# Batch-0 self-attention: score-bank rotation, a separate PSUM bank for the key rows, the order of steps in the head loop, and PE warm-up matmuls

A Trainium2 kernel in raw Bass, reviewed for correctness before it was run.

## The reference

~~~python
import numpy as np
import jax
import jax.numpy as jnp
def _softmax(x, axis=-1):
    return jax.nn.softmax(x, axis=axis)
def _gelu(x):
    return jax.nn.gelu(x, approximate=True)
def _silu(x):
    return jax.nn.silu(x)
def _sigmoid(x):
    return jax.nn.sigmoid(x)
def _layernorm(x, axis=-1, eps=1e-05):
    m = jnp.mean(x, axis=axis, keepdims=True)
    v = jnp.var(x, axis=axis, keepdims=True)
    return (x - m) / jnp.sqrt(v + eps)
def _scatter_add(tgt, idx, src, axis=0):
    return tgt.at[idx].add(src)
def _segment_sum(src, seg, n):
    return jax.ops.segment_sum(src, seg, n)
kernel_name = 'mk_decoder_postln_d1_seqx_r8_62f0ae'
def setup_inputs(seed: int=0):
    np.random.seed(seed)
    _w = jnp.asarray
    def _rec_inputs():
        import jax
        import jax.numpy as jnp
        _rk = jax.random.key(seed)
        x = -0.0003929 + 0.9999 * jax.random.normal(jax.random.fold_in(_rk, 1), (2, 256, 128), jnp.float32)
        _lenS = 256 - jax.random.randint(jax.random.fold_in(_rk, 7), (2,), 0, max(1, 256 // 4) + 1, jnp.int32)
        _lenS2 = 512 - jax.random.randint(jax.random.fold_in(_rk, 8), (2,), 0, max(1, 512 // 4) + 1, jnp.int32)
        _ctx_1024P = jax.random.normal(jax.random.fold_in(_rk, 11), (2, 16, 128), jnp.float32)
        _ctx_1024c = jax.random.dirichlet(jax.random.fold_in(_rk, 511), 0.3 * jnp.ones((16,), jnp.float32), (2, 512))
        _ctx_1024t = jnp.einsum('bsk,bkd->bsd', _ctx_1024c, _ctx_1024P)
        _ctx_1024t = _ctx_1024t * jax.lax.rsqrt(jnp.mean(jnp.square(_ctx_1024t)) + 1e-12) * 0.953939
        ctx_1024 = 4.13588e-05 + 0.999923 * (_ctx_1024t + 0.3 * jax.random.normal(jax.random.fold_in(_rk, 611), (2, 512, 128), jnp.float32))
        return (x, ctx_1024)
    x, ctx_1024 = _rec_inputs()
    def _L0_attn_setup():
        import jax, jax.numpy as jnp
        import numpy as np
        EPS = 1e-06
        ROPE_BASE = 10000.0
        def _rope(t):
            B, T, H, D = t.shape
            half = D // 2
            inv_freq = 1.0 / ROPE_BASE ** (jnp.arange(0, half, dtype=jnp.float32) * 2.0 / D)
            ang = jnp.arange(T, dtype=jnp.float32)[:, None] * inv_freq[None, :]
            cos = jnp.cos(ang)[None, :, None, :]
            sin = jnp.sin(ang)[None, :, None, :]
            x1, x2 = (t[..., :half], t[..., half:])
            return jnp.concatenate([x1 * cos - x2 * sin, x2 * cos + x1 * sin], axis=-1)
        def _rmsnorm(t, w):
            ms = jnp.mean(t * t, axis=-1, keepdims=True)
            return t * jax.lax.rsqrt(ms + EPS) * w
        key = jax.random.key(seed)
        k1, k2, k3 = jax.random.split(key, 3)
        B, T, C, H = (2, 256, 128, 16)
        D = C // H
        s = 1.0 / np.sqrt(C)
        return {'x': jax.random.normal(k1, (B, T, C), dtype=jnp.float32), 'w_qkv': jax.random.normal(k2, (3 * C, C), dtype=jnp.float32) * s, 'w_out': jax.random.normal(k3, (C, C), dtype=jnp.float32) * s, 'q_norm_w': jnp.ones((D,), dtype=jnp.float32), 'k_norm_w': jnp.ones((D,), dtype=jnp.float32)}
    _L0_attn_all = _L0_attn_setup()
    _L0_attn_in = {k: v for k, v in _L0_attn_all.items() if k in ('w_qkv', 'w_out', 'q_norm_w', 'k_norm_w')}
    del _L0_attn_all
    def _L0_xattn_setup():
        import jax, jax.numpy as jnp
        import numpy as np
        H = 128
        B = 8
        L_CHAR = 256
        L_SUB = 128
        def _linear(x, W, b):
            return jnp.einsum('blh,oh->blo', x, W) + b
        def _interp_linear(x, out_len):
            L_in = x.shape[1]
            pos = (jnp.arange(out_len, dtype=x.dtype) + 0.5) * (L_in / out_len) - 0.5
            pos = jnp.clip(pos, 0.0, L_in - 1)
            lo = jnp.floor(pos).astype(jnp.int32)
            hi = jnp.minimum(lo + 1, L_in - 1)
            w = (pos - lo.astype(x.dtype))[None, :, None]
            return x[:, lo] * (1 - w) + x[:, hi] * w
        key = jax.random.key(seed)
        ks = jax.random.split(key, 18)
        s = 0.02
        inp = {'char_emb': jax.random.normal(ks[0], (B, L_CHAR, H), jnp.float32), 'subword_emb': jax.random.normal(ks[1], (B, L_SUB, H), jnp.float32)}
        names = ['Wq_c', 'Wk_s', 'Wv_s', 'Wq_s', 'Wk_c', 'Wv_c']
        for i, n in enumerate(names):
            inp[n] = jax.random.normal(ks[2 + 2 * i], (H, H), jnp.float32) * s
            inp['b' + n[1:]] = jax.random.normal(ks[3 + 2 * i], (H,), jnp.float32) * s
        inp['Wg'] = jax.random.normal(ks[14], (H, 2 * H), jnp.float32) * s
        inp['bg'] = jax.random.normal(ks[15], (H,), jnp.float32) * s
        return inp
    _L0_xattn_all = _L0_xattn_setup()
    _L0_xattn_in = {k: v for k, v in _L0_xattn_all.items() if k in ('Wq_c', 'bq_c', 'Wk_s', 'bk_s', 'Wv_s', 'bv_s', 'Wq_s', 'bq_s', 'Wk_c', 'bk_c', 'Wv_c', 'bv_c', 'Wg', 'bg')}
    del _L0_xattn_all
    def _L0_ffn_setup():
        import jax, jax.numpy as jnp
        import numpy as np
        B, L, D = (2, 128, 128)
        HID, E, K = (256, 8, 2)
        key = jax.random.key(seed)
        ks = jax.random.split(key, 4)
        std = 0.02
        return {'x': jax.random.normal(ks[0], (B, L, D), dtype=jnp.float32), 'router_scale': jnp.ones((D,), dtype=jnp.float32), 'router_w': jax.random.normal(ks[1], (D, E), dtype=jnp.float32) * std, 'gating_w': jax.random.normal(ks[2], (E, 2, HID, D), dtype=jnp.float32) * std, 'linear_w': jax.random.normal(ks[3], (E, HID, D), dtype=jnp.float32) * std, 'per_expert_scale': jnp.ones((E,), dtype=jnp.float32)}
    _L0_ffn_all = _L0_ffn_setup()
    _L0_ffn_in = {k: v for k, v in _L0_ffn_all.items() if k in ('router_scale', 'router_w', 'gating_w', 'linear_w', 'per_expert_scale')}
    del _L0_ffn_all
    return {'x': x, 'ctx_1024': ctx_1024, 'L0_attn_w_qkv': _L0_attn_in['w_qkv'], 'L0_attn_w_out': _L0_attn_in['w_out'], 'L0_attn_q_norm_w': _L0_attn_in['q_norm_w'], 'L0_attn_k_norm_w': _L0_attn_in['k_norm_w'], 'L0_xattn_Wq_c': _L0_xattn_in['Wq_c'], 'L0_xattn_bq_c': _L0_xattn_in['bq_c'], 'L0_xattn_Wk_s': _L0_xattn_in['Wk_s'], 'L0_xattn_bk_s': _L0_xattn_in['bk_s'], 'L0_xattn_Wv_s': _L0_xattn_in['Wv_s'], 'L0_xattn_bv_s': _L0_xattn_in['bv_s'], 'L0_xattn_Wq_s': _L0_xattn_in['Wq_s'], 'L0_xattn_bq_s': _L0_xattn_in['bq_s'], 'L0_xattn_Wk_c': _L0_xattn_in['Wk_c'], 'L0_xattn_bk_c': _L0_xattn_in['bk_c'], 'L0_xattn_Wv_c': _L0_xattn_in['Wv_c'], 'L0_xattn_bv_c': _L0_xattn_in['bv_c'], 'L0_xattn_Wg': _L0_xattn_in['Wg'], 'L0_xattn_bg': _L0_xattn_in['bg'], 'L0_ffn_router_scale': _L0_ffn_in['router_scale'], 'L0_ffn_router_w': _L0_ffn_in['router_w'], 'L0_ffn_gating_w': _L0_ffn_in['gating_w'], 'L0_ffn_linear_w': _L0_ffn_in['linear_w'], 'L0_ffn_per_expert_scale': _L0_ffn_in['per_expert_scale']}
def reference(x, ctx_1024, L0_attn_w_qkv, L0_attn_w_out, L0_attn_q_norm_w, L0_attn_k_norm_w, L0_xattn_Wq_c, L0_xattn_bq_c, L0_xattn_Wk_s, L0_xattn_bk_s, L0_xattn_Wv_s, L0_xattn_bv_s, L0_xattn_Wq_s, L0_xattn_bq_s, L0_xattn_Wk_c, L0_xattn_bk_c, L0_xattn_Wv_c, L0_xattn_bv_c, L0_xattn_Wg, L0_xattn_bg, L0_ffn_router_scale, L0_ffn_router_w, L0_ffn_gating_w, L0_ffn_linear_w, L0_ffn_per_expert_scale):
    import jax
    import jax.numpy as jnp
    def _L0_attn_ref(x, w_qkv, w_out, q_norm_w, k_norm_w):
        import jax, jax.numpy as jnp
        import numpy as np
        EPS = 1e-06
        ROPE_BASE = 10000.0
        def _rope(t):
            B, T, H, D = t.shape
            half = D // 2
            inv_freq = 1.0 / ROPE_BASE ** (jnp.arange(0, half, dtype=jnp.float32) * 2.0 / D)
            ang = jnp.arange(T, dtype=jnp.float32)[:, None] * inv_freq[None, :]
            cos = jnp.cos(ang)[None, :, None, :]
            sin = jnp.sin(ang)[None, :, None, :]
            x1, x2 = (t[..., :half], t[..., half:])
            return jnp.concatenate([x1 * cos - x2 * sin, x2 * cos + x1 * sin], axis=-1)
        def _rmsnorm(t, w):
            ms = jnp.mean(t * t, axis=-1, keepdims=True)
            return t * jax.lax.rsqrt(ms + EPS) * w
        B, T, C = x.shape
        H = 16
        D = C // H
        qkv = x @ w_qkv.T
        q, k, v = jnp.split(qkv, 3, axis=-1)
        q = q.reshape(B, T, H, D)
        k = k.reshape(B, T, H, D)
        v = v.reshape(B, T, H, D)
        q = _rmsnorm(_rope(q), q_norm_w)
        k = _rmsnorm(_rope(k), k_norm_w)
        scale = 1.0 / np.sqrt(D)
        attn = jnp.einsum('bqhd,bkhd->bhqk', q, k) * scale
        causal = jnp.tril(jnp.ones((T, T), dtype=bool))
        attn = jnp.where(causal[None, None], attn, -jnp.inf)
        attn = jax.nn.softmax(attn, axis=-1)
        out = jnp.einsum('bhqk,bkhd->bqhd', attn, v).reshape(B, T, C)
        return out @ w_out.T
    def _L0_xattn_ref(char_emb, subword_emb, Wq_c, bq_c, Wk_s, bk_s, Wv_s, bv_s, Wq_s, bq_s, Wk_c, bk_c, Wv_c, bv_c, Wg, bg):
        import jax, jax.numpy as jnp
        import numpy as np
        H = 128
        B = 8
        L_CHAR = 256
        L_SUB = 128
        def _linear(x, W, b):
            return jnp.einsum('blh,oh->blo', x, W) + b
        def _interp_linear(x, out_len):
            L_in = x.shape[1]
            pos = (jnp.arange(out_len, dtype=x.dtype) + 0.5) * (L_in / out_len) - 0.5
            pos = jnp.clip(pos, 0.0, L_in - 1)
            lo = jnp.floor(pos).astype(jnp.int32)
            hi = jnp.minimum(lo + 1, L_in - 1)
            w = (pos - lo.astype(x.dtype))[None, :, None]
            return x[:, lo] * (1 - w) + x[:, hi] * w
        h = char_emb.shape[-1]
        scale = 1.0 / jnp.sqrt(jnp.asarray(h, char_emb.dtype))
        Q_char = _linear(char_emb, Wq_c, bq_c)
        K_sub = _linear(subword_emb, Wk_s, bk_s)
        V_sub = _linear(subword_emb, Wv_s, bv_s)
        scores = jnp.einsum('bqh,bkh->bqk', Q_char, K_sub) * scale
        char2sub = jnp.einsum('bqk,bkh->bqh', jax.nn.softmax(scores, axis=-1), V_sub)
        Q_sub = _linear(subword_emb, Wq_s, bq_s)
        K_char = _linear(char_emb, Wk_c, bk_c)
        V_char = _linear(char_emb, Wv_c, bv_c)
        scores2 = jnp.einsum('bqh,bkh->bqk', Q_sub, K_char) * scale
        sub2char = jnp.einsum('bqk,bkh->bqh', jax.nn.softmax(scores2, axis=-1), V_char)
        L_char = char_emb.shape[1]
        if sub2char.shape[1] != L_char:
            sub2char = _interp_linear(sub2char, L_char)
        gate_in = jnp.concatenate([char2sub, sub2char], axis=-1)
        gate = jax.nn.sigmoid(jnp.einsum('blh,oh->blo', gate_in, Wg) + bg)
        return gate * char2sub + (1 - gate) * sub2char
    def _L0_ffn_ref(x, router_scale, router_w, gating_w, linear_w, per_expert_scale):
        import jax, jax.numpy as jnp
        import numpy as np
        B, L, D = (2, 128, 128)
        HID, E, K = (256, 8, 2)
        d = x.shape[-1]
        var = jnp.mean(jnp.square(x), axis=-1, keepdims=True)
        r_in = x * jax.lax.rsqrt(var + 1e-06)
        r_in = r_in * jax.lax.rsqrt(jnp.array(d, dtype=r_in.dtype)) * router_scale
        logits = jnp.dot(r_in, router_w).astype(jnp.float32)
        probs = jax.nn.softmax(logits, axis=-1)
        _, top_k_idx = jax.lax.top_k(logits, K)
        indicator = jax.nn.one_hot(top_k_idx, probs.shape[-1], dtype=probs.dtype)
        gate_weights = indicator.sum(axis=-2) * probs
        renorm = jnp.sum(gate_weights, axis=-1, keepdims=True)
        renorm = jnp.where(renorm > 0.0, renorm, 1.0)
        weights = probs / renorm
        top_k_w = jnp.take_along_axis(weights, top_k_idx, axis=-1)
        combine = jnp.einsum('blke,blk->ble', indicator, top_k_w)
        combine = combine * per_expert_scale
        gate0 = jnp.einsum('bld,ehd->bleh', x, gating_w[:, 0])
        gate1 = jnp.einsum('bld,ehd->bleh', x, gating_w[:, 1])
        act = jax.nn.gelu(gate0) * gate1
        out = jnp.einsum('bleh,ehd,ble->bld', act, linear_w, combine)
        return out.astype(x.dtype)
    x = _layernorm(x + _L0_attn_ref(x, L0_attn_w_qkv, L0_attn_w_out, L0_attn_q_norm_w, L0_attn_k_norm_w), axis=-1)
    x = _layernorm(x + _L0_xattn_ref(x, ctx_1024, L0_xattn_Wq_c, L0_xattn_bq_c, L0_xattn_Wk_s, L0_xattn_bk_s, L0_xattn_Wv_s, L0_xattn_bv_s, L0_xattn_Wq_s, L0_xattn_bq_s, L0_xattn_Wk_c, L0_xattn_bk_c, L0_xattn_Wv_c, L0_xattn_bv_c, L0_xattn_Wg, L0_xattn_bg), axis=-1)
    x = _layernorm(x + _L0_ffn_ref(x, L0_ffn_router_scale, L0_ffn_router_w, L0_ffn_gating_w, L0_ffn_linear_w, L0_ffn_per_expert_scale), axis=-1)
    return x
_drawn_inputs = setup_inputs
def setup_inputs(seed=0):
    import zlib
    import numpy as np
    out = dict(_drawn_inputs(seed))
    spreads = {'L0_attn_q_norm_w': (1.0, 0.2),
     'L0_attn_k_norm_w': (1.0, 0.6),
     'L0_ffn_router_scale': (1.0, 0.6),
     'L0_ffn_per_expert_scale': (1.0, 0.6)}
    factors = {'L0_xattn_Wq_c': 8.0,
     'L0_xattn_bq_c': 8.0,
     'L0_xattn_Wk_s': 8.0,
     'L0_xattn_bk_s': 8.0,
     'L0_xattn_bv_s': 5.371,
     'L0_xattn_Wq_s': 8.0,
     'L0_xattn_bq_s': 8.0,
     'L0_xattn_Wk_c': 8.0,
     'L0_xattn_bk_c': 8.0,
     'L0_xattn_Wv_c': 4.843,
     'L0_xattn_bv_c': 5.506,
     'L0_xattn_Wg': 8.0,
     'L0_xattn_bg': 8.0,
     'L0_ffn_router_w': 8.0,
     'L0_ffn_gating_w': 8.0,
     'L0_ffn_linear_w': 8.0}
    for name, (base, spread) in spreads.items():
        noise = np.random.default_rng([zlib.crc32(name.encode()), seed]).standard_normal(out[name].shape)
        drawn = base * np.exp(spread * noise) if base else spread * noise
        out[name] = jnp.asarray(drawn.astype(out[name].dtype))
    for name, factor in factors.items():
        out[name] = (out[name] * factor).astype(out[name].dtype)
    return out
~~~

## The kernel before

This version passed the check below.

Parts that the change does not touch are left out, as marked.

~~~python
from contextlib import ExitStack
import concourse.bass as bass
from concourse import mybir
F32 = mybir.dt.float32
BF16 = mybir.dt.bfloat16
U16 = mybir.dt.uint16
U32 = mybir.dt.uint32
ALU = mybir.AluOpType
ACT = mybir.ActivationFunctionType
AX = mybir.AxisListType
P = 128
B, T, C = 2, 256, 128
H, D = 16, 8
L = 512
E, HID = 8, 256
N = B * T
NT = N // P
HT = HID // P
M = B * H
BLOCKS = 3
PIECES = 3
LOWEST = -1e30
Q_PIECE = (0, 1, 2, 0, 1, 0)
K_PIECE = (0, 0, 0, 1, 1, 2)
CF = {"ident": (0, 128), "cos": (128, 384), "sin": (384, 640), "mean8": (640, 768), "pair": (768, 832)}
CB = {"ident": (0, 128), "mask": (128, 256), "sel_expert": (256, 256 + E * P),
      "sel_rows": (256 + E * P, 256 + E * P + 12 * P)}
CBW = 256 + E * P + 12 * P
WX = ["Wq_c", "Wk_s", "Wv_s", "Wq_s", "Wk_c", "Wv_c", "Wg_c", "Wg_s"]
SM = {"bq_c": 0, "bk_s": 1, "bv_s": 2, "bq_s": 3, "bk_c": 4, "bv_c": 5, "bg": 6, "q_norm": 7, "k_norm": 8,
      "router_scale": 9, "router_w": 10, "expert_scale": 18}
SMW = 26
def post_norm_decoder(nc, xT, x_tok, ctxT, w_qkv, w_out, w_x, small, gating, linear, const_f, const_b, out):
    ctx = ExitStack()
    def sb(name, shape, dt=F32):
        return ctx.enter_context(nc.sbuf_tensor(name, shape, dt))
    def sem(name):
        return ctx.enter_context(nc.semaphore(name))
    with ctx:
# ... lines 40 to 51 left out
        eps_ln = sb("eps_ln", [P, 1])
        warm = sb("warm", [P, 512], BF16)
        def constf(name):
            return cf[:, CF[name][0]:CF[name][1]]
        def constb(name, rows=P):
            return cb[0:rows, CB[name][0]:CB[name][1]]
        def wx(name):
            return wx_s[:, WX.index(name), :]
        def smcol(name, n=1):
            return sm_s[:, SM[name]:SM[name] + n]
        def diagonal(flat, at):
            return bass.AP(flat.tensor, flat.offset + at, [list(flat.ap[0]), [P + D, H // 2], [1, D]])
        ident = constf("ident")
        identb = constb("ident")
        sel_expert = constb("sel_expert", PIECES * E).rearrange("r (e m) -> r e m", e=E)
        sel_rows = constb("sel_rows").rearrange("r (o i n m) -> r o i n m", o=2, i=2, n=PIECES)
        cos = constf("cos").rearrange("p (o t) -> p o t", o=1)
        sin = constf("sin").rearrange("p (o t) -> p o t", o=1)
        arena = sb("arena", [P, 7 * 2 * N])
        at = [0]
        def later(n):
            at[0] += n
            assert at[0] <= 7 * 2 * N
            return arena[:, at[0] - n:at[0]]
        def early(i):
            return arena[:, i * 2 * N:(i + 1) * 2 * N].rearrange("p (i n) -> p i n", i=2)
        sq, lnms, rstd, rot_c, rot_s, rot, qkn = (early(i) for i in range(7))
        res = sb("res", [P, 2, N])
        piece = sb("piece", [P, 2, PIECES, N], BF16)
        Q6 = sb("Q6", [P, H, N], BF16)
        K6 = sb("K6", [P, H // 2, N], BF16)
        VP = sb("VP", [P, NT, H, P])
        nmax = sb("nmax", [P, M, 2])
# ... lines 85 to 123 left out
        hbg = sb("hbg", [P, 1])
        eg = res[:, 1, :]
        eg1 = later(N)
        gate = later(N)
        rw = sb("rw", [P, E])
        nhalf = sb("nhalf", [P, 2])
        sd2 = sb("sd2", [P, NT])
        ms2 = sb("ms2", [P, NT])
        rr2 = sb("rr2", [P, NT])
        logit = sb("logit", [P, NT, E])
        nml = sb("nml", [P, NT])
        shift = sb("shift", [P, NT, E])
        ex = sb("ex", [P, NT, E])
        beats = sb("beats", [P, NT, E, E])
        ties = sb("ties", [P, NT, E, E])
        rank = sb("rank", [P, NT, E])
        lower = sb("lower", [P, E, E])
        gw = sb("gw", [P, NT, E])
        ren = sb("ren", [P, NT])
        renr = sb("renr", [P, NT])
        cw = sb("cw", [P, NT, E])
        comb = sb("comb", [P, NT, E])
        combr = sb("combr", [P, NT, E])
        combp = sb("combp", [P, NT, PIECES, E], BF16)
        combT = sb("combT", [PIECES * E, N], BF16)
        x2c = Q6[:, :, :].rearrange("p h n -> p (h n)").bitcast(F32).rearrange("p (b e n) -> p b e n", b=B, e=E)
        gl = later(1024).rearrange("p (i n) -> p i n", i=4)
        acts = later(1024).rearrange("p (i n) -> p i n", i=4)
        psum = ctx.enter_context(nc.psum_tensor("psum", [P, 8, 512], F32))
        banks = [psum[:, i, :] for i in range(8)]
        XBANKS = ((6, 0, 1), (7, 2, 3))
        FBANKS = (4, 5, 0)
        SPREAD, DOWN = 6, (1, 2)
        def bk(b, i):
            return banks[XBANKS[b]["ABC".index(i)]]
        def score_bank(m):
            return banks[m % 4 if m < H else 2 + m % 2]
        def trans_bank(m):
            return banks[4 + m % 2]
        qs = nc.dram_tensor("q_pieces", [H, PIECES, D, T], BF16).ap()
        ks = nc.dram_tensor("k_rows", [H, len(K_PIECE), D, T], BF16).ap()
        names = """in_x in_wqkv in_small in_cf in_cb in_ctx in_wx in_xtok in_wout in_gat in_lin
            zeroed_q zeroed_k zeroed_v consts eps
            proj vproj sq_done ms_done rs_done rot_done qkn_done p0 p1 p2 r1d r2d q_saved k_saved q6_in k6_in rows_mm q_rows k_rows vp_done
            ctx_mm ctx_ev s_done max_done exp_done t_mm t_done_v t_done_a pv_done rsum_done attn_done
            wout_done pre_done xn_done x2n_done xt_mm xt_done x2t_mm x2t_done
            qkc_mm qkc_done vc_mm vc_done s1_mm nm1_done exp1_done p1n_done pt1_mm pt1_done
            s2_mm nm2_done exp2_done pair_done pt2_mm pt2_done c2s_mm s2c_mm c2s_done s2c_done gate_mm eg_done gate_read mix_done
            mix_mm rw_done rr2_done logit_mm logit_done ex_done comb_done combT_mm combT_done bc_mm x2c_done warm_ready
            gates_mm gl_done act_done out_mm y_ready stored chain_v chain_a chain_p""".split()
        S = {n: sem(n) for n in names}
        mv_done = [sem("mv_done%d" % i) for i in range(3)]
        rsln_done = [sem("rsln_done%d" % i) for i in range(3)]
        SCALE = float(D) ** -0.5
        XSCALE = float(C) ** -0.5
        def transposed(m):
            return (S["t_done_a"], m // 4 + 1) if m % 4 == 3 else (S["t_done_v"], m - m // 4 + 1)
        block = ctx.enter_context(nc.Block())
        @block.sync
        def _(sp):
            sp.dma_start(xT_s[:, :], xT).then_inc(S["in_x"], 16)
            sp.dma_start(cf[:, :], const_f).then_inc(S["in_cf"], 16)
            sp.dma_start(ctxT_s[:, :], ctxT).then_inc(S["in_ctx"], 16)
            sp.dma_start(cb[:, :].bitcast(U16), const_b).then_inc(S["in_cb"], 16)
            late = slice(T, 2 * T)
            for n, (ready, count) in enumerate((("p0", 2), ("p1", 2), ("p2", 2))):
                sp.wait_ge(S[ready], count)
                sp.dma_start(qs[:, n], piece[:, 0, n, late]).then_inc(S["q_saved"], 16)
                for row, p in enumerate(K_PIECE):
                    if p == n:
                        sp.dma_start(ks[:, row], piece[:, 1, n, late]).then_inc(S["k_saved"], 16)
            sp.wait_ge(S["q_saved"], 3 * 16)
            sp.wait_ge(S["zeroed_q"], 1)
            q_rows = [(0, 3), (3, 2), (5, 1)]
            for odd in range(2):
                src = qs.rearrange("(p o) n d t -> o (n d) p t", o=2)[odd]
                for at, n in q_rows:
                    r0 = 64 * odd + at * D
                    sp.dma_start(Q6[r0:r0 + n * D, odd:H:2, late], src[0:n * D]).then_inc(S["q6_in"], 16)
            sp.wait_ge(S["k_saved"], 16 * len(K_PIECE))
            sp.wait_ge(S["zeroed_k"], 1)
            for odd in range(2):
                src = ks.rearrange("(p o) n d t -> o (n d) p t", o=2)[odd]
                sp.dma_start(K6[64 * odd:64 * odd + len(K_PIECE) * D, :, late], src).then_inc(S["k6_in"], 16)
            sp.dma_start(x_s[:, :, :], x_tok).then_inc(S["in_xtok"], 16)
            sp.dma_start(wout_s[:, :], w_out).then_inc(S["in_wout"], 16)
# ... lines 210 to 217 left out
        def _(pool):
# ... lines 219 to 225 left out
            nc.gpsimd.memset(eps_ln[:, :], 1e-5).then_inc(S["eps"], 1)
            nc.gpsimd.memset(K6[:, :, :].bitcast(U32), 0).then_inc(S["zeroed_k"], 1)
            nc.gpsimd.memset(VP[:, 0:2, :, :], 0.0)
            link(nc.gpsimd.memset(VP[:, 2:4, :, :], 0.0))
# ... lines 230 to 237 left out
            pool.wait_ge(S["p0"], 2)
            nc.gpsimd.tensor_tensor(res[:, 1, :], qkn[:, 1, :], piece[:, 1, 0, :], ALU.subtract).then_inc(S["r2d"], 1)
            pool.wait_ge(S["p1"], 2)
            pool.wait_ge(S["r2d"], 1)
            nc.gpsimd.tensor_tensor(piece[:, 1, 2, :], res[:, 1, :], piece[:, 1, 1, :], ALU.subtract).then_inc(S["p2"], 1)
            def rs_norm(i, b):
                t2 = slice(2 * b, 2 * b + 2)
# ... lines 245 to 263 left out
        def _(act):
# ... lines 265 to 269 left out
            A = nc.scalar.activation
# ... lines 271 to 282 left out
                link(A(lnms[:, i, :], banks[5 + i], ACT.Ln, bias=eps_rms[:, :]))
                A(rstd[:, i, :], lnms[:, i, :], ACT.Exp, scale=-0.5).then_inc(S["rs_done"], 1)
            act.wait_ge(S["qkn_done"], 1)
            A(piece[:, 0, 0, :], qkn[:, 0, :], ACT.Copy).then_inc(S["p0"], 1)
            act.wait_ge(S["qkn_done"], 2)
            A(piece[:, 1, 0, :], qkn[:, 1, :], ACT.Copy).then_inc(S["p0"], 1)
            act.wait_ge(S["r1d"], 1)
            A(piece[:, 0, 1, :], res[:, 0, :], ACT.Copy).then_inc(S["p1"], 1)
            act.wait_ge(S["r2d"], 1)
            A(piece[:, 1, 1, :], res[:, 1, :], ACT.Copy).then_inc(S["p1"], 1)
            act.wait_ge(S["ctx_mm"], 1)
            A(KsT[:, 0, :], banks[0], ACT.Identity, bias=smcol("bk_s")).then_inc(S["ctx_ev"], 1)
            act.wait_ge(S["ctx_mm"], 2)
            A(KsT[:, 1, :], banks[1], ACT.Identity, bias=smcol("bk_s")).then_inc(S["ctx_ev"], 1)
            act.wait_ge(S["ctx_mm"], 5)
            A(Vs[:, 0:4, :], banks[4].rearrange("p (t c) -> p t c", t=4), ACT.Copy).then_inc(S["ctx_ev"], 1)
            act.wait_ge(S["ctx_mm"], 6)
            A(Vs[:, 4:8, :], banks[5].rearrange("p (t c) -> p t c", t=4), ACT.Copy).then_inc(S["ctx_ev"], 1)
            def rows_out(p):
                act.wait_ge(S["rows_mm"], p + 1)
                act.wait_ge(S["zeroed_q"], 1)
                A(Q6[0:64, 2 * p, 0:T], banks[7][0:64, 0:T], ACT.Copy)
                A(Q6[64:128, 2 * p + 1, 0:T], banks[7][64:128, 0:T], ACT.Copy).then_inc(S["q_rows"], 1)
            def exps(m):
                act.wait_ge(S["max_done"], m + 1)
                if m >= 4:
                    act.wait_ge(S["t_mm"], m - 3)
                A(probs[:, m % 4, 0:P], score_bank(m)[:, 0:P], ACT.Exp, bias=nmax[:, m, 0:1])
                A(probs[:, m % 4, P:3 * P], score_bank(m)[:, P:3 * P], ACT.Exp, bias=nmax[:, m, 1:2]).then_inc(S["exp_done"], 1)
            def trans_out(m):
                act.wait_ge(S["t_mm"], m + 1)
                if m >= 4:
                    act.wait_ge(S["pv_done"], m - 3)
                A(probsT[:, m % 4, :], trans_bank(m)[:, 0:BLOCKS * P], ACT.Copy).then_inc(S["t_done_a"], 1)
            def heads(first, last):
                for m in range(first, last):
                    if m < M:
                        exps(m)
                    if m < H - 2 and m % 2 == 0:
                        rows_out(m // 2 + 1)
                    if m >= 2 and (m - 2) % 4 == 3:
                        trans_out(m - 2)
            def sums(b):
                act.wait_ge(S["pv_done"], H * (b + 1))
                A(lnsum[0:64, b, :], banks[6 + b][64:128, 0:T], ACT.Ln)
                link(A(lnsum[64:128, b, :], banks[6 + b][0:64, T:2 * T], ACT.Ln))
                A(rsum[:, b, :], lnsum[:, b, :], ACT.Exp, scale=-1.0).then_inc(S["rsum_done"], 1)
            def v_out(b):
                act.wait_ge(S["vc_mm"], b + 1)
                A(Vc[:, 2 * b:2 * b + 2, :], bk(b, "B")[:, 0:T].rearrange("p (t c) -> p t c", t=2), ACT.Copy).then_inc(S["vc_done"], 1)
            def exp1(b):
                for t in (2 * b, 2 * b + 1):
                    if t == 2:
                        act.wait_ge(S["pv_done"], M)
                    act.wait_ge(S["nm1_done"], t + 1)
                    A(P1[:, b, t % 2, :], bk(b, "CB"[t % 2]), ACT.Exp, bias=nm1[:, t:t + 1], accum_out=sum1[:, t:t + 1]).then_inc(S["exp1_done"], 1)
            def exp2(b, half):
                for s in (2 * half, 2 * half + 1):
                    t = 4 * b + s
                    act.wait_ge(S["nm2_done"], 2 * b + half + 1)
                    A(P2[:, b, s, :], bk(b, "AC"[s // 2])[:, (s % 2) * T:(s % 2 + 1) * T], ACT.Exp, bias=nm2[:, t:t + 1],
                      accum_out=sum2[:, t:t + 1]).then_inc(S["exp2_done"], 1)
            def pt1_out(t):
                b = t // 2
                act.wait_ge(S["pt1_mm"], t + 1)
                A(PT1[:, b, :, (t % 2) * P:(t % 2 + 1) * P], bk(b, "BA"[t % 2]).rearrange("p (k q) -> p k q", k=4),
                  ACT.Copy).then_inc(S["pt1_done"], 1)
            def gate_exp(b):
                act.wait_ge(S["gate_mm"], b + 1)
                A(eg[:, b * T:(b + 1) * T], bk(b, "C")[:, 0:T], ACT.Exp, scale=-1.0, bias=nbg[:, :]).then_inc(S["eg_done"], 1)
            def gate_tanh(b):
                act.wait_ge(S["gate_mm"], b + 1)
                A(eg[:, b * T:(b + 1) * T], bk(b, "C")[:, 0:T], ACT.Tanh, scale=0.5, bias=hbg[:, :]).then_inc(S["eg_done"], 1)
            def c2s_out(b):
                act.wait_ge(S["c2s_mm"], b + 1)
                A(c2s[:, b * T:(b + 1) * T], bk(b, "B")[:, 0:T], ACT.Identity, bias=smcol("bv_s")).then_inc(S["c2s_done"], 1)
# ... lines 359 to 366 left out
            def gelu(n):
# ... lines 368 to 370 left out
                A(gl[:, n % 4, :], banks[FBANKS[n % 3]][:, 0:T], ACT.Gelu_apprx_tanh).then_inc(S["gl_done"], 1)
            rows_out(0)
            heads(0, 19)
            sums(0)
# ... lines 375 to 410 left out
        def _(dve):
# ... lines 412 to 416 left out
            V = nc.vector
            V.memset(warm[:, :], 0.0).then_inc(S["warm_ready"], 1)
            V.memset(Q6[:, :, :].bitcast(U32), 0).then_inc(S["zeroed_q"], 1)
            dve.wait_ge(S["in_small"], 16)
            V.tensor_scalar(nbg[:, :], smcol("bg"), -1.0, None, ALU.mult)
            V.tensor_scalar(hbg[:, :], smcol("bg"), 0.5, None, ALU.mult)
            link(V.tensor_scalar(qscale[:, :], smcol("q_norm"), SCALE, None, ALU.mult))
            V.tensor_scalar(rw[:, :], smcol("router_w", E), smcol("router_scale"), XSCALE, ALU.mult, ALU.mult).then_inc(S["rw_done"], 1)
            dve.wait_ge(S["in_cf"], 16)
            for i in range(2):
                dve.wait_ge(S["proj"], 2 + 2 * i)
                v3 = lambda ap: ap.rearrange("p (b t) -> p b t", b=B)
                V.tensor_tensor(v3(rot_s[:, i, :]), v3(banks[2 * i + 1]), sin.broadcast_to([P, B, T]), ALU.mult)
                dve.wait_ge(S["sq_done"], i + 1)
                link(V.tensor_tensor(v3(rot_c[:, i, :]), v3(banks[2 * i]), cos.broadcast_to([P, B, T]), ALU.mult))
                V.tensor_tensor(rot[:, i, :], rot_c[:, i, :], rot_s[:, i, :], ALU.add).then_inc(S["rot_done"], 1)
            for i, w in enumerate((qscale[:, :], smcol("k_norm"))):
                dve.wait_ge(S["rs_done"], i + 1)
                dve.wait_ge(S["rot_done"], i + 1)
                V.scalar_tensor_tensor(out=qkn[:, i, :], in0=rot[:, i, :], scalar=w, in1=rstd[:, i, :],
                                       op0=ALU.mult, op1=ALU.mult).then_inc(S["qkn_done"], 1)
            dve.wait_ge(S["p0"], 1)
            dve.wait_ge(S["qkn_done"], 1)
            V.tensor_tensor(res[:, 0, :], qkn[:, 0, :], piece[:, 0, 0, :], ALU.subtract).then_inc(S["r1d"], 1)
            dve.wait_ge(S["vproj"], 1)
            dve.wait_ge(S["zeroed_v"], 1)
            for half in range(2):
                for t in range(NT):
                    own = VP[:, t, half * (H // 2):(half + 1) * (H // 2), :].rearrange("p h c -> p (h c)")
                    src = banks[4][:, t * P + half * 64:t * P + half * 64 + 64].rearrange("p (h d) -> p h d", d=D)
                    ins = V.tensor_copy(diagonal(own, 64 * half), src)
            ins.then_inc(S["vp_done"], 1)
            dve.wait_ge(S["p1"], 1)
            dve.wait_ge(S["r1d"], 1)
            V.tensor_tensor(piece[:, 0, 2, :], res[:, 0, :], piece[:, 0, 1, :], ALU.subtract).then_inc(S["p2"], 1)
            for b in range(B):
                dve.wait_ge(S["ctx_mm"], 3 + b)
                V.tensor_scalar(QsT[:, b, :], banks[2 + b], smcol("bq_s"), XSCALE, ALU.add, ALU.mult).then_inc(S["ctx_ev"], 1)
            def rows_out(p):
                dve.wait_ge(S["rows_mm"], p + 1)
                dve.wait_ge(S["q_rows"], p + 1)
                dve.wait_ge(S["zeroed_k"], 1)
                V.tensor_copy(K6[:, p, 0:T], banks[7][:, T:2 * T]).then_inc(S["k_rows"], 1)
            def maxes(m):
                dve.wait_ge(S["s_done"], m + 1)
                V.tensor_reduce(nmax[:, m, 0:1], score_bank(m)[:, 0:P], AX.X, ALU.max, negate=True)
                V.tensor_reduce(nmax[:, m, 1:2], score_bank(m)[:, P:3 * P], AX.X, ALU.max, negate=True).then_inc(S["max_done"], 1)
            def trans_out(m):
                dve.wait_ge(S["t_mm"], m + 1)
                if m >= 4:
                    dve.wait_ge(S["pv_done"], m - 3)
                V.tensor_copy(probsT[:, m % 4, :], trans_bank(m)[:, 0:BLOCKS * P]).then_inc(S["t_done_v"], 1)
            def heads(first, last):
                for m in range(first, last):
                    if m < M:
                        maxes(m)
                    if m < H - 2 and m % 2 == 0:
                        rows_out(m // 2 + 1)
                    if m >= 2 and (m - 2) % 4 != 3:
                        trans_out(m - 2)
            def attn_norm(b):
                dve.wait_ge(S["rsum_done"], b + 1)
                c = slice(b * T, (b + 1) * T)
                V.tensor_tensor(attnT[0:64, c], banks[6 + b][0:64, 0:T], rsum[0:64, b, :], ALU.mult)
                V.tensor_tensor(attnT[64:128, c], banks[6 + b][64:128, T:2 * T], rsum[64:128, b, :], ALU.mult).then_inc(S["attn_done"], 1)
            def norm_in(i, b, psum, other, mm, count):
                t2 = slice(2 * b, 2 * b + 2)
                dve.wait_ge(S[mm], count)
                link(V.tensor_tensor(pre[:, i, t2, :], psum, other[:, t2, :], ALU.add))
                for t in (2 * b, 2 * b + 1):
                    ins = V.bn_stats(stats[:, i, t, :], pre[:, i, t, :])
                link(ins)
                for t in (2 * b, 2 * b + 1):
                    ins = V.bn_aggr(mv[:, i, t, :], stats[:, i, t, :])
                ins.then_inc(mv_done[i], 1)
            def norm_out(i, b, dst, done):
                dve.wait_ge(rsln_done[i], b + 1)
                dve.wait_ge(mv_done[i], b + 1)
                for t in (2 * b, 2 * b + 1):
                    V.tensor_scalar(dst[:, t, :], pre[:, i, t, :], mv[:, i, t, 0:1], rs_ln[:, i, t:t + 1],
                                    ALU.subtract, ALU.mult).then_inc(S[done], 1)
            def xT_out(i, b):
                dst = (x1T, x2T)[i]
                dve.wait_ge(S[("xt_mm", "x2t_mm")[i]], b + 1)
                V.tensor_copy(dst[:, b * T:(b + 1) * T], bk(b, "A")[:, 0:T]).then_inc(S[("xt_done", "x2t_done")[i]], 1)
            def qk_out(b):
                dve.wait_ge(S["qkc_mm"], b + 1)
                c = slice(b * T, (b + 1) * T)
                V.tensor_scalar(QcT[:, c], bk(b, "A")[:, 0:T], smcol("bq_c"), XSCALE, ALU.add, ALU.mult)
                V.tensor_scalar(KcT[:, c], bk(b, "A")[:, T:2 * T], smcol("bk_c"), None, ALU.add).then_inc(S["qkc_done"], 1)
            def max1(b):
                for t in (2 * b, 2 * b + 1):
                    dve.wait_ge(S["s1_mm"], t + 1)
                    V.tensor_reduce(nm1[:, t:t + 1], bk(b, "CB"[t % 2]), AX.X, ALU.max, negate=True).then_inc(S["nm1_done"], 1)
# ... lines 511 to 569 left out
            def combine(b):
                t2 = slice(2 * b, 2 * b + 2)
                def wide(ap):
                    return ap.rearrange("p (t o) -> p t o", o=1).broadcast_to([P, 2, E])
                dve.wait_ge(S["ex_done"], 2 * (b + 1))
                link(V.scalar_tensor_tensor(out=gw[:, t2, :], in0=rank[:, t2, :], scalar=1.5, in1=ex[:, t2, :],
# ... lines 576 to 610 left out
            def ffn(first, last):
                for n in range(first, last):
                    if n % HT == 1 and n // HT + 1 != E and n // HT + 1 < B * E:
                        scaled(n // HT + 1)
                    acts_of(n)
            def y_out(b):
                norm_out(2, b, y_s, "y_ready")
            rows_out(0)
            heads(0, 19)
            attn_norm(0)
# ... lines 621 to 687 left out
        def _(pe):
            def mm(out, lhsT, rhs, start=True, stop=True, **kw):
                return nc.tensor.matmul(out, lhsT, rhs, start=start, stop=stop, **kw)
            pe.wait_ge(S["warm_ready"], 1)
            for _ in range(8):
                mm(banks[7], warm[:, 0:P], warm[:, :])
            pe.wait_ge(S["in_x"], 16)
            pe.wait_ge(S["in_wqkv"], 16)
            for i in range(4):
                mm(banks[i], wqkv_s[:, i, :], xT_s[:, :]).then_inc(S["proj"], 1)
            for t in range(NT):
                ins = mm(banks[4][:, t * P:(t + 1) * P], xT_s[:, t * P:(t + 1) * P], wqkv_s[:, 4, :])
            ins.then_inc(S["vproj"], 1)
            pe.wait_ge(S["in_cf"], 16)
            for i in range(2):
                pe.wait_ge(S["sq_done"], i + 1)
                mm(banks[5 + i], constf("mean8"), sq[:, i, :]).then_inc(S["ms_done"], 1)
            pe.wait_ge(S["in_ctx"], 16)
            pe.wait_ge(S["in_wx"], 16)
            pe.wait_ge(S["rot_done"], 2)
            for j, w in enumerate(("Wk_s", "Wq_s")):
                for b in range(B):
                    mm(banks[2 * j + b], wx(w), ctxT_s[:, b * L:(b + 1) * L]).then_inc(S["ctx_mm"], 1)
            pe.wait_ge(S["vp_done"], 1)
            pe.wait_ge(S["rs_done"], 1)
            for b in range(B):
                for t in range(4):
                    k = 4 * b + t
                    ins = mm(banks[4 + b][:, t * P:(t + 1) * P], ctxT_s[:, k * P:(k + 1) * P], wx("Wv_s"))
                ins.then_inc(S["ctx_mm"], 1)
            mask = constb("mask").rearrange("p (o k) -> p o k", o=1).broadcast_to([P, 2, P])
            pe.wait_ge(S["in_cb"], 16)
            pe.wait_ge(S["ctx_ev"], 6)
            def rows(p):
                r = slice(32 * (p // 2), 32 * (p // 2) + 32)
                if p:
                    pe.wait_ge(S["k_rows"], p)
                for i in range(2):
                    for n in range(PIECES):
                        ins = mm(banks[7][:, i * T:(i + 1) * T], sel_rows[r, p % 2, i, n, :], piece[r, i, n, 0:T],
                                 start=(n == 0), stop=(n == PIECES - 1))
                ins.then_inc(S["rows_mm"], 1)
            def scores(m):
                b, h = m // H, m % H
                if m >= H:
                    pe.wait_ge(S["exp_done"], m - 1)
                elif m >= 4:
                    pe.wait_ge(S["exp_done"], m - 3)
                if b == 0:
                    pe.wait_ge(S["k_rows"], m // 2 + 1)
                elif m == H:
                    pe.wait_ge(S["q6_in"], 6 * 16)
                    pe.wait_ge(S["k6_in"], 2 * 16)
                o = score_bank(m)
                q0 = b * T
                diag = o[:, 0:4 * P].rearrange("p (n k) -> p n k", n=2)[:, :, 0:P]
                mm(diag, identb, mask, stop=False, skip_group_check=True)
                mm(o[:, P:3 * P], Q6[:, h, q0 + P:q0 + T], K6[:, h // 2, q0:q0 + T], start=False, stop=False, skip_group_check=True)
                mm(o[:, 0:P], Q6[:, h, q0:q0 + P], K6[:, h // 2, q0:q0 + P], start=False,
                   skip_group_check=True).then_inc(S["s_done"], 1)
            def transposes(m):
                pe.wait_ge(S["exp_done"], m + 1)
                if m >= 2:
                    pe.wait_ge(*transposed(m - 2))
                for i in range(BLOCKS):
                    ins = nc.tensor.transpose(trans_bank(m)[:, i * P:(i + 1) * P], probs[:, m % 4, i * P:(i + 1) * P], ident)
                ins.then_inc(S["t_mm"], 1)
            def values(m):
                b, h = m // H, m % H
                pe.wait_ge(*transposed(m))
                acc = banks[6 + b][:, (h // 8) * T:(h // 8 + 1) * T]
                mm(acc, VP[:, 2 * b, h, :], probsT[:, m % 4, 0:T], start=(h % 8 == 0), stop=False, skip_group_check=True)
                mm(acc[:, P:T], VP[:, 2 * b + 1, h, :], probsT[:, m % 4, T:T + P], start=False, stop=(h % 8 == 7),
                   skip_group_check=True).then_inc(S["pv_done"], 1)
            def heads(first, last):
                for m in range(first, last):
                    if m < M:
                        scores(m)
                    if m < H - 2 and m % 2 == 0:
                        rows(m // 2 + 1)
                    if 2 <= m < M + 2:
                        transposes(m - 2)
                    if m >= 3:
                        values(m - 3)
            def attn_out(b):
                pe.wait_ge(S["in_wout"], 16)
                pe.wait_ge(S["attn_done"], b + 1)
                for t in (2 * b, 2 * b + 1):
                    ins = mm(bk(b, "A")[:, (t % 2) * P:(t % 2 + 1) * P], attnT[:, t * P:(t + 1) * P], wout_s[:, :])
                ins.then_inc(S["wout_done"], 1)
            def x_t(i, b):
                src = (x1, x2)[i]
                pe.wait_ge(S[("xn_done", "x2n_done")[i]], 2 * (b + 1))
                for t in (2 * b, 2 * b + 1):
                    ins = nc.tensor.transpose(bk(b, "A")[:, (t % 2) * P:(t % 2 + 1) * P], src[:, t, :], ident)
                ins.then_inc(S[("xt_mm", "x2t_mm")[i]], 1)
            def qk_char(b):
                c = slice(b * T, (b + 1) * T)
                pe.wait_ge(S["xt_done"], b + 1)
                mm(bk(b, "A")[:, 0:T], wx("Wq_c"), x1T[:, c])
                mm(bk(b, "A")[:, T:2 * T], wx("Wk_c"), x1T[:, c]).then_inc(S["qkc_mm"], 1)
            def v_char(b):
                for t in (2 * b, 2 * b + 1):
                    ins = mm(bk(b, "B")[:, (t % 2) * P:(t % 2 + 1) * P], x1T[:, t * P:(t + 1) * P], wx("Wv_c"))
                ins.then_inc(S["vc_mm"], 1)
            def s1(b):
                pe.wait_ge(S["qkc_done"], b + 1)
                for t in (2 * b, 2 * b + 1):
                    if t % 2:
                        pe.wait_ge(S["vc_done"], b + 1)
                    mm(bk(b, "CB"[t % 2]), QcT[:, t * P:(t + 1) * P], KsT[:, b, :]).then_inc(S["s1_mm"], 1)
            def s2(b, half):
                if half:
                    pe.wait_ge(S["exp1_done"], 2 * b + 1)
                for s in (2 * half, 2 * half + 1):
                    ins = mm(bk(b, "AC"[half])[:, (s % 2) * T:(s % 2 + 1) * T], QsT[:, b, s * P:(s + 1) * P], KcT[:, b * T:(b + 1) * T])
                ins.then_inc(S["s2_mm"], 1)
            def pt1(b, q):
                t = 2 * b + q
                pe.wait_ge(S["p1n_done"], t + 1)
                pe.wait_ge(*((S["exp1_done"], 2 * b + 2) if q == 0 else (S["exp2_done"], 4 * b + 2)))
                for k in range(4):
                    ins = nc.tensor.transpose(bk(b, "BA"[q])[:, k * P:(k + 1) * P], P1[:, b, q, k * P:(k + 1) * P], ident)
# ... lines 811 to 851 left out
                ins.then_inc(S["combT_mm"], 1)
            def spread(m):
                b, e = m // E, m % E
                pe.wait_ge(S["combT_done"], b + 1)
                if m >= 1:
                    pe.wait_ge(S["x2c_done"], m)
                mm(banks[SPREAD][:, 0:T], sel_expert[:, e, :], combT[:, b * T:(b + 1) * T]).then_inc(S["bc_mm"], 1)
            def gates(n):
                b, e, ht = n // (E * HT), n // HT % E, n % HT
                if n == 0:
                    pe.wait_ge(S["t_done_v"], M - M // 4)
                    pe.wait_ge(S["t_done_a"], M // 4)
                    pe.wait_ge(S["in_gat"], 32)
                pe.wait_ge(S["x2t_done"], b + 1)
                if n >= 3:
                    pe.wait_ge(S["act_done"], n - 2)
                mm(banks[FBANKS[n % 3]][:, 0:T], gat_s[:, e, 0, ht, :], x2T[:, b * T:(b + 1) * T])
                pe.wait_ge(S["x2c_done"], b * E + e + 1)
                mm(banks[FBANKS[n % 3]][:, T:2 * T], gat_s[:, e, 1, ht, :], x2c[:, b, e, :]).then_inc(S["gates_mm"], 1)
            def down(n):
                b, e, ht = n // (E * HT), n // HT % E, n % HT
                i = n % (E * HT)
                if n == 0:
                    pe.wait_ge(S["in_lin"], 16)
                pe.wait_ge(S["act_done"], n + 1)
                for t in range(2):
                    ins = mm(banks[DOWN[b]][:, t * P:(t + 1) * P], acts[:, n % 4, t * P:(t + 1) * P], lin_s[:, e, ht, :],
                             start=(i == 0 and t == 0), stop=(i == E * HT - 1), skip_group_check=True)
                ins.then_inc(S["out_mm"], 1)
            def ffn(first, last):
                for n in range(first, last):
                    gates(n)
                    if n % HT == 1 and n // HT + 1 != E and n // HT + 1 < B * E:
                        spread(n // HT + 1)
                    if n >= 1:
                        down(n - 1)
            pe.wait_ge(S["p2"], 2)
            rows(0)
            heads(0, 20)
            attn_out(0)
            heads(20, 22)
            x_t(0, 0)
            heads(22, 23)
            qk_char(0)
            v_char(0)
            heads(23, 24)
            s1(0)
            heads(24, 26)
            s2(0, 0)
            heads(26, 27)
            pt1(0, 0)
            s2(0, 1)
            heads(27, 29)
            pt1(0, 1)
            heads(29, 30)
            pt2(0)
            heads(30, 31)
            c2s_mm(0)
            heads(31, 32)
            s2c_mm(0)
            heads(32, 34)
            gate_mm(0)
            heads(34, M + 3)
            mix_t(0)
            attn_out(1)
            x_t(1, 0)
            x_t(0, 1)
            logit_mm(0)
            qk_char(1)
            v_char(1)
            s1(1)
            comb_t(0)
            s2(1, 0)
# ... lines 925 to 948 left out
def _constants():
    import numpy as np
    def bf16_bits(a):
        return (np.ascontiguousarray(a, np.float32).view(np.uint32) >> 16).astype(np.uint16)
    ident = np.eye(P, dtype=np.float32)
    half = D // 2
# ... lines 955 to 957 left out
    cos = np.tile(np.concatenate([c, c]), (H, 1))
    sin = np.tile(np.concatenate([-s, s]), (H, 1))
# ... lines 960 to 966 left out
    for n in range(PIECES):
        sel_expert[n * E + np.arange(E), np.arange(E)] = 1.0
    sel_rows = np.zeros((P, 2, 2, PIECES, P), np.float32)
    for r in range(P):
        pair, odd, d = r // 16, r // D % 2, r % D
        for i, pieces in enumerate((Q_PIECE, K_PIECE)):
            for slot, n in enumerate(pieces):
                sel_rows[r, pair % 2, i, n, 64 * odd + slot * D + d] = 1.0
    const_b = bf16_bits(np.concatenate([ident, mask, sel_expert.reshape(P, -1), sel_rows.reshape(P, -1)], 1))
    return np.ascontiguousarray(const_f), const_b
def kernel(**inputs):
    import numpy as np
# ... lines 979 to 985 left out
    def cols(m):
        return m.reshape(P, C).T
    wx = {n: a["L0_xattn_" + n].T for n in WX if not n.startswith("Wg")}
    wx["Wg_c"], wx["Wg_s"] = a["L0_xattn_Wg"][:, :C].T, a["L0_xattn_Wg"][:, C:].T
    small = [a["L0_xattn_" + n][:, None] for n in ("bq_c", "bk_s", "bv_s", "bq_s", "bk_c", "bv_c", "bg")]
    small += [np.tile(a["L0_attn_q_norm_w"], H)[:, None], np.tile(a["L0_attn_k_norm_w"], H)[:, None]]
# ... lines 992 to 1009 left out
    args = [nc.dram_tensor(k, v.shape, mb.dt.from_np(v.dtype), kind="ExternalInput").ap() for k, v in arrays.items()]
    out = nc.dram_tensor("out", (P, NT, C), mb.dt.float32, kind="ExternalOutput").ap()
    post_norm_decoder(nc, *args, out)
    r = run(nc, [arrays], core_ids=[0])
    y = r.results[0]["out"]
    return np.ascontiguousarray(y.transpose(1, 0, 2)).reshape(B, T, C)
~~~

## The change

The query and key row expansions of batch 0 move to two PSUM banks (7 and 3), so ScalarE and VectorE can evacuate them at the same time instead of one after the other. To free bank 3, scores of the first 16 heads rotate over three banks instead of four. The rows for the next head pair are issued before the scores of the current head, so their evacuation starts earlier in the step. Eight dummy matmuls into bank 6 keep TensorE busy while it waits for the last bf16 pieces.

~~~diff
--- before.py
+++ after.py
@@ -156,9 +156,9 @@
         SPREAD, DOWN = 6, (1, 2)
         def bk(b, i):
             return banks[XBANKS[b]["ABC".index(i)]]
         def score_bank(m):
-            return banks[m % 4 if m < H else 2 + m % 2]
+            return banks[m % 3 if m < H else 2 + m % 2]
         def trans_bank(m):
             return banks[4 + m % 2]
         qs = nc.dram_tensor("q_pieces", [H, PIECES, D, T], BF16).ap()
         ks = nc.dram_tensor("k_rows", [H, len(K_PIECE), D, T], BF16).ap()
@@ -315,12 +315,12 @@
                     act.wait_ge(S["pv_done"], m - 3)
                 A(probsT[:, m % 4, :], trans_bank(m)[:, 0:BLOCKS * P], ACT.Copy).then_inc(S["t_done_a"], 1)
             def heads(first, last):
                 for m in range(first, last):
+                    if m < H - 2 and m % 2 == 0:
+                        rows_out(m // 2 + 1)
                     if m < M:
                         exps(m)
-                    if m < H - 2 and m % 2 == 0:
-                        rows_out(m // 2 + 1)
                     if m >= 2 and (m - 2) % 4 == 3:
                         trans_out(m - 2)
             def sums(b):
                 act.wait_ge(S["pv_done"], H * (b + 1))
@@ -453,11 +453,10 @@
                 dve.wait_ge(S["ctx_mm"], 3 + b)
                 V.tensor_scalar(QsT[:, b, :], banks[2 + b], smcol("bq_s"), XSCALE, ALU.add, ALU.mult).then_inc(S["ctx_ev"], 1)
             def rows_out(p):
                 dve.wait_ge(S["rows_mm"], p + 1)
-                dve.wait_ge(S["q_rows"], p + 1)
                 dve.wait_ge(S["zeroed_k"], 1)
-                V.tensor_copy(K6[:, p, 0:T], banks[7][:, T:2 * T]).then_inc(S["k_rows"], 1)
+                V.tensor_copy(K6[:, p, 0:T], banks[3][:, 0:T]).then_inc(S["k_rows"], 1)
             def maxes(m):
                 dve.wait_ge(S["s_done"], m + 1)
                 V.tensor_reduce(nmax[:, m, 0:1], score_bank(m)[:, 0:P], AX.X, ALU.max, negate=True)
                 V.tensor_reduce(nmax[:, m, 1:2], score_bank(m)[:, P:3 * P], AX.X, ALU.max, negate=True).then_inc(S["max_done"], 1)
@@ -467,12 +466,12 @@
                     dve.wait_ge(S["pv_done"], m - 3)
                 V.tensor_copy(probsT[:, m % 4, :], trans_bank(m)[:, 0:BLOCKS * P]).then_inc(S["t_done_v"], 1)
             def heads(first, last):
                 for m in range(first, last):
+                    if m < H - 2 and m % 2 == 0:
+                        rows_out(m // 2 + 1)
                     if m < M:
                         maxes(m)
-                    if m < H - 2 and m % 2 == 0:
-                        rows_out(m // 2 + 1)
                     if m >= 2 and (m - 2) % 4 != 3:
                         trans_out(m - 2)
             def attn_norm(b):
                 dve.wait_ge(S["rsum_done"], b + 1)
@@ -720,21 +719,23 @@
             pe.wait_ge(S["ctx_ev"], 6)
             def rows(p):
                 r = slice(32 * (p // 2), 32 * (p // 2) + 32)
                 if p:
+                    pe.wait_ge(S["q_rows"], p)
                     pe.wait_ge(S["k_rows"], p)
                 for i in range(2):
                     for n in range(PIECES):
-                        ins = mm(banks[7][:, i * T:(i + 1) * T], sel_rows[r, p % 2, i, n, :], piece[r, i, n, 0:T],
+                        ins = mm(banks[(7, 3)[i]][:, 0:T], sel_rows[r, p % 2, i, n, :], piece[r, i, n, 0:T],
                                  start=(n == 0), stop=(n == PIECES - 1))
                 ins.then_inc(S["rows_mm"], 1)
             def scores(m):
                 b, h = m // H, m % H
                 if m >= H:
                     pe.wait_ge(S["exp_done"], m - 1)
-                elif m >= 4:
-                    pe.wait_ge(S["exp_done"], m - 3)
+                elif m >= 3:
+                    pe.wait_ge(S["exp_done"], m - 2)
                 if b == 0:
+                    pe.wait_ge(S["q_rows"], m // 2 + 1)
                     pe.wait_ge(S["k_rows"], m // 2 + 1)
                 elif m == H:
                     pe.wait_ge(S["q6_in"], 6 * 16)
                     pe.wait_ge(S["k6_in"], 2 * 16)
@@ -760,12 +761,12 @@
                 mm(acc[:, P:T], VP[:, 2 * b + 1, h, :], probsT[:, m % 4, T:T + P], start=False, stop=(h % 8 == 7),
                    skip_group_check=True).then_inc(S["pv_done"], 1)
             def heads(first, last):
                 for m in range(first, last):
+                    if m < H - 2 and m % 2 == 0:
+                        rows(m // 2 + 1)
                     if m < M:
                         scores(m)
-                    if m < H - 2 and m % 2 == 0:
-                        rows(m // 2 + 1)
                     if 2 <= m < M + 2:
                         transposes(m - 2)
                     if m >= 3:
                         values(m - 3)
@@ -884,8 +885,10 @@
                     if n % HT == 1 and n // HT + 1 != E and n // HT + 1 < B * E:
                         spread(n // HT + 1)
                     if n >= 1:
                         down(n - 1)
+            for _ in range(8):
+                mm(banks[6], warm[:, 0:P], warm[:, :])
             pe.wait_ge(S["p2"], 2)
             rows(0)
             heads(0, 20)
             attn_out(0)
~~~

## The check

The check is the build for the chip, then a run in the instruction-level simulator with its race detector on. The run must end, and the outputs must be finite and agree with the reference within bounds. The ways it can end:

A. it passes
B. a data race: two accesses to the same memory (SBUF, PSUM or DRAM) that nothing orders, a PSUM bank conflict among them
C. a semaphore race: a wait that different increments can meet, or an increment or clear that is not ordered with a wait and can change what the wait sees
D. deadlock or hang: instructions wait on each other for ever, whether the build finds the cycle, the simulator stops, or the run times out
E. NaN or inf turns up in an output or on the way
F. wrong values: finite, but they differ from the reference by more than the check allows
G. a read of memory that was never written or still holds another tile's data, or an access out of bounds
H. the build refuses the kernel: no space, an operand or instruction that the hardware rules do not allow, or a check of the builder such as low-precision accumulation
I. the chip stops the program with an error

## The review, before the run

**Warm-up into bank 6 (least trusted).** The new `mm(banks[6], warm...)` runs before `pe.wait_ge(S["p2"], 2)`. That wait used to stand between PE and bank 6.
- The last reader of bank 6 is ScalarE's `A(lnms[:, i, :], banks[5 + i], ACT.Ln...)` at i=1. PE itself waits only for `rs_done` 1, which covers bank 5.
- The matmuls do stand after `pe.wait_ge(S["ctx_ev"], 6)`. There are exactly six increments: four from ScalarE and two from VectorE, so all six are needed.
- ScalarE's four follow `act.wait_ge(S["qkn_done"], 2)`. VectorE gives the second `qkn_done` only after `rs_done` 2, which the Exp behind the linked Ln increments. The chain is closed by semaphores.
- `warm` has its own buffer and `warm_ready` was already waited for. `values(0)` later opens bank 6 with start=True on the same engine, so stale written-bits do not matter.

**Score banks 0, 1, 2 for m < 16.** Scores m reuses the bank of m-3, and `pe.wait_ge(S["exp_done"], m - 2)` means exps(m-3) is complete. `exps` waits for `max_done`, so VectorE's read is covered too. The first uses of banks 0–2 follow `ctx_ev` 6.

**Change of rotation at m = 16.**
- Scores 16 takes bank 2, last used by m=14 (14 % 3 = 2), and waits for `exp_done` 15. That is enough.
- Scores 17 takes bank 3, last used by the key half of rows(7). VectorE's read gives `k_rows` 8, and PE waited for 8 at scores 14 (14//2+1).
- Scores 18 reuses bank 2 from m=16 and waits for 17.
- Bank 0 (last m=15) and bank 1 (last m=13) pass to cross-attention at `v_char(0)` and `s1(0)`. By then PE has waited for `exp_done` 21 or more.

**Banks 7 and 3 for rows.** rows(p) writes both. `rows_mm` is on the last bank-3 matmul, and PE matmuls complete in order. ScalarE reads only bank 7 and VectorE only `banks[3][:, 0:T]`, so the dropped `q_rows` wait on VectorE removes no needed bank ordering between these two engines. Bank 7 becomes the batch-1 accumulator at `values(16)`, in step 19, after `q_rows` 8 was seen at scores 14.

**Q6 and K6.** `k_rows` used to imply `q_rows`; it no longer does, and scores now waits for both with m//2+1. Evacuation for pair p+1 writes other columns than the ones being read for pair p. VectorE's later reuse of Q6 as `x2c` is ordered after ScalarE's writes through `q_rows`, PE and `s_done`.

**Counts and deadlock.** rows runs for p=0 and then p=1..7 at m=0,2..12, so there are eight increments each of `rows_mm`, `q_rows` and `k_rows`; the largest wait is 8. All three engines moved their rows call to the front of the step alike.
- PE step m needs `q_rows` and `k_rows` m//2+1 (others' step m-2, or the prologue), `exp_done` m-2 (step m-3), `exp_done` m-1 for transposes (step m-2) and `transposed(m-3)` (step m-1).
- ScalarE at step m needs PE's and VectorE's step m; VectorE at step m needs PE's step m. PE never needs another engine's step m, so no cycle forms. For m ≥ 16 the wait reaches step m-2, as before.

**Semaphores.** `q_rows`, `k_rows`, `rows_mm` and `exp_done` each have one incrementing engine and are never cleared.

**Accumulation.** Each rows half is now alone in its bank, with start at n=0 and stop at n=2. No group is left open in bank 3 before it. In scores, the start on the masked diagonal clears the bank, so bank 3's old row data cannot leak in. All 384 columns read are written.

**Numerics and shapes.** Products and order of summation are unchanged; `[P, T]` at column 0 fits the bank. No operand kind is new.

Chances: A 94%, B 2.5%, C 0.5%, D 1%, E 0.3%, F 0.7%, G 0.4%, H 0.4%, I 0.2%.

Forecast: A

## The result

The version passed the check.

## Which parts matter

Each of these was run through the same check:

- the change without its part at lines 319 to 459 (from `if m < M:`) of the kernel before: deadlocked ("DeadlockException: Deadlock detected! / simulate(): machine quiescent with 19 timeline(s) still parked — deadlock: /   core 0 I-118: parked on SemWait { wait: SyncWait { sync_type: semaphore, id: 200, ant_name: Some("mv_done0"), wait_mode: sem_ge_imm, wait_value: Some(1), wait_reg: None }, receive_overhead_ns: 35 }")
- the change without its part at lines 724 to 727 (from `pe.wait_ge(S["k_rows"], p)`) of the kernel before: failed with a data race ("PsumBankConflict: PSUM bank conflict (core 0): PE WRITE(psum) and the earlier Activation READ(psum) both use PSUM bank 7, partitions 0-31, and nothing orders them: the earlier instruction is Activation instruction #18 and engine PE is only synchronized with Activation instructions through #17. Two engines may not access one 2048-byte PSUM bank within the same 32-partition quadrant at the same time, reads included and whether or not their bytes overlap (here partitions 0-63 on Activation and 0-127 on PE): the bank is one single-ported RAM per partition an")
- the change without its part at lines 734 to 737 (from `elif m >= 4:`) of the kernel before: failed with a data race ("RaceCondition: Single-core race (core 0) / READ(Q6) without proper synchronization with prior op WRITE(Q6) which is Activation instruction #58, but this READ is only synchronized with Activation instructions through #57. / Prior Instruction I-271 : ACT Activation wait:S[zeroed_q]>=1 out=[dt.bfloat16@Q6_set+7168:[[8192, 64], [1, 256]]] in=[dt.float32@psum_set+3584:[[4096, 64], [1, 256]], 0, 1, 0] func=ActivationFunctionType.Copy ")

## Why

**Query rows in Q6: `pe.wait_ge(S["q_rows"], m // 2 + 1)` in scores.** Before the change VectorE waited for `q_rows` before it gave `k_rows`, so `k_rows` covered ScalarE's writes too. That wait on VectorE is gone, and PE now needs both semaphores.

The run without lines 734 to 737 shows where this counts. Its reported write has offset 7168 and row step 8192 in Q6. That is 14 × 512 elements, so it is `Q6[0:64, 14, 0:T]` from `rows_out(7)`.
- Up to m = 13, rows(m//2+1) stands before scores(m), in the same step or the one before, and already waits for `q_rows` m//2+1.
- At m = 14 there is no rows call, so only the wait in scores orders the read.

**Score banks over three.** That same run also went back to `elif m >= 4` with `exp_done` m-3, one too few for three banks. The message shown names only Q6, with PE synchronised through #57.

Counting back from #58 as the first copy of `rows_out(7)` (step 12), #57 is the second exp of exps(11), which gives `exp_done` 12. The reverted line asks for only 11 at m = 14. The 12 comes from transposes(11) in PE step 13. In general transposes(m-3), one step earlier, already waits for `exp_done` m-2. So for 3 ≤ m < 16 the new wait repeats an order that exists. Reverting it alone was not run.

**Banks 7 and 3: `pe.wait_ge(S["q_rows"], p)` and `banks[(7, 3)[i]]` in rows.** Without lines 724 to 727, PE's write to bank 7 conflicts with Activation #18. Counting back forty ACT instructions from #58, through seven `rows_out` (0 to 6), twelve `exps` (0 to 11) and `trans_out` 3 and 7 (14 + 24 + 2), makes #18 the first copy of `rows_out(0)`. Its partitions 0-63 agree. The writer is then rows(1), which in that run waited only for `k_rows` 1, and `k_rows` 1 no longer says that ScalarE's `rows_out(0)` is done. The part holds both the wait and the bank split, so the run does not separate them. By the code, the wait is needed with the split as well, since ScalarE reads bank 7 either way.

**Order in the head loops.** The part at lines 319 to 459 puts ScalarE's loop back to exps first and restores VectorE's `q_rows` wait and its read of bank 7. VectorE's own loop and PE stay new.
- ScalarE, step 0: `exps(0)` stands before `rows_out(1)`. It waits for `max_done` 1.
- VectorE, step 0: `rows_out(1)` stands before `maxes(0)`. It waits for `q_rows` 2.
- ScalarE gives `q_rows` 2 only after `exps(0)`, and VectorE gives `max_done` 1 only after `rows_out(1)`.

That cycle is read from the code. The message names a wait on `mv_done0`, one of 19 parked timelines. `norm_in` increments `mv_done[0]` on VectorE for the first normalisation, which comes after the attention, so that wait is a consequence. In the passing version VectorE's `rows_out` needs no `q_rows`, and both loops have rows first. By reading, either edit alone would break this cycle; neither was run alone.

**Warm-up into bank 6.** The last earlier reader of bank 6 is the i = 1 Ln. Its linked Exp gives `rs_done` 2, which leads through `qkn_done` 2 to ScalarE's `ctx_ev` increments. PE has waited for `ctx_ev` 6, and exactly six exist. `values(0)` opens the bank with start=True on the same engine. No run with the warm-up placed earlier is shown.

**Change of rotation at m = 16.** Scores 16 reuses bank 2 from m = 14 and waits for `exp_done` 15. Scores 17 takes bank 3, whose last row data was read before `k_rows` 8, awaited at scores 14. The passing run agrees; no run isolates this place.

## On a chip

The pass shows that no unordered access was found and that the values agree in the simulator. It leaves open any gain from the eight warm-up matmuls and the split banks, because no timing is shown. The Trainium skill's PSUM page says that on silicon a bank collision ends in an error status and wrong data instead of a stall, so a chip run depends on the same semaphore orders holding there.

## The review in hindsight

The forecast was right. The deciding steps were these: `k_rows` "used to imply `q_rows`; it no longer does, and scores now waits for both"; rows(p) waits for both semaphores; and all three engines moved their rows call alike. The runs with parts left out fail at these places, two with races on ScalarE's evacuation and one with a deadlock.

The review credits the bank rotation to `pe.wait_ge(S["exp_done"], m - 2)`. That is correct but not the only order: transposes(m-3) on PE already waited for that count one step earlier. It also did not notice that the `q_rows` wait in scores carries the order alone only at m = 14, where the one pair without a following rows call begins. Neither point alters a conclusion.

The place it trusted least, the warm-up into bank 6, was closed by counting the six `ctx_ev` increments and following the chain back to the Ln. No run tests that place separately.

## What to carry to other kernels

When a wait is removed because two evacuations now run side by side, list everything the later semaphore used to imply, and check that every consumer is still ordered after the earlier one; here both the bank writer and the Q6 reader needed their own wait. Check the last trips of a pipelined loop separately, because a wait inside a prefetch step can hide a missing one until the prefetch stops. When steps in a loop are reordered, compare the order on every engine together with the waits inside the moved step: one engine in the old order plus one old wait closed a cycle here.
